# A change to a kernel

A Trainium2 kernel in raw Bass. Each change is traced through the code before it is run; then its result is given, and at the end why.

## The inputs

From the reference program:

~~~python
kernel_name = 'mk_early_fusion_d1_tok_img1024_r4_9833e4'
~~~

The reference program's inputs, by name, type and shape:

~~~text
x: float32 [32, 3, 96, 96]
txt: float32 [32, 32, 256]
L0_tok_W: float32 [768, 256]
L0_tok_b: float32 [256]
L0_tok_cls_token: float32 [1, 1, 256]
L0_tok_pos_embedding: float32 [1, 37, 256]
L0_tok_gamma: float32 [256]
L0_tok_beta: float32 [256]
L0_attn_Wq: float32 [256, 1024]
L0_attn_Wk: float32 [256, 1024]
L0_attn_Wv: float32 [256, 1024]
L0_attn_Wo: float32 [1024, 256]
L0_attn_rel_bias_table: float32 [32, 16]
L0_ffn_gate_w: float32 [256, 8]
L0_ffn_Wu: float32 [8, 256, 64]
L0_ffn_Wv: float32 [8, 256, 64]
L0_ffn_Wo: float32 [8, 64, 256]
~~~

## The kernel

This version passes the check below. Parts that the changes do not touch are left out, as marked.

~~~python
from contextlib import ExitStack
import numpy as np
import concourse.bass as bass
from concourse import mybir
F32 = mybir.dt.float32
F32R = mybir.dt.float32r
ALU = mybir.AluOpType
ACT = mybir.ActivationFunctionType
AX = mybir.AxisListType
P = 128
BATCH, CHAN, IMG, PATCH = 32, 3, 96, 16
SIDE = IMG // PATCH
# ... lines 13 to 15 left out
S = NTOK + NTXT
D = 256
KD = D // P
PDIM = CHAN * PATCH * PATCH
KT = PDIM // P
HEADS, DH = 16, 64
PAIRS = HEADS // 2
HALF = PAIRS // 2
GB = 4
GROUPS = BATCH // GB
COLS = GB * S
RT = 92
TILES = COLS // RT
XTILES = BATCH * NPATCH // P
E, R = 8, 64
# ... lines 31 to 36 left out
KEYS = P // BUCKETS
EPS = 1e-5
SCALE = DH ** -0.5
PIECE = 768
BANKS = 3
# ... lines 42 to 44 left out
def slot_jobs(b, n):
    m = PAIRS * b + n
    f, a, k = b + 1, b, b - 1
    qk = pair_job("q", m + 3) + pair_job("k", m + 3)
    v = pair_job("vback", m + 1) + pair_job("vT", m + 2)
    tok = [("tok", b + 2, 0)] if 1 <= b < XTILES - 2 else []
    early_tok = [("tok", 2, 0)] if b < 0 else []
    xf = [("xf", f, 0), ("xf", f, 1)] if f > 0 else []
# ... lines 53 to 59 stand in the diff
        6: (qk[:1] + [("wT", k, 0)] + qk[1:] + [("mix", k, 0), ("mix", k, 1)],
            v[:1] + [("mix", k, 2)] + v[1:] + [("mix", k, 3)]),
        7: (qk + early_tok, v + [("down", k, 0), ("down", k, 1)]),
    }[n]
    if b == LAST and n == 2:
        second = v
    if b == LAST and n == 3:
        first = [("xb", k, 0), ("xb", k, 1)] + first
# ... lines 68 to 72 left out
TAIL = [("yback", LAST - 1, 0), ("yback", LAST - 1, 1)] + [(kind, LAST, i) for kind, i in (
    ("wob", 0), ("wob", 1), ("aback", 0), ("aback", 1), ("xb", 0), ("xb", 1), ("u", 0), ("logit", 0), ("v", 0), ("u", 1),
    ("v", 1), ("u", 2), ("v", 2), ("wT", 0), ("u", 3), ("v", 3), ("mix", 0), ("mix", 1), ("mix", 2), ("mix", 3))]
START = [("tok", 0, 0), ("tok", 1, 0), ("xf", 0, 0), ("xf", 0, 1)]
# ... lines 77 to 79 left out
SIDED = ("xf", "xb", "logit")
NUMBER = {j: i for i, j in enumerate(ORDER)}
SIDES = {j: i for i, j in enumerate(j for j in ORDER if j[0] in SIDED)}
class Job:
    def __init__(self, kind, g, i):
        self.number = NUMBER[kind, g, i]
        self.bank = self.number % BANKS
        self.before = self.number // BANKS
        self.sided = SIDES.get((kind, g, i), 0) + 1
# ... lines 89 to 104 left out
def build(nc, xp, txt, wtok, btok, cls, pos, posx, gamma, beta, wqkv, wo, table, gatew, wup, wdown, onehot, h0, out):
    with ExitStack() as ctx:
# ... lines 107 to 110 left out
        def sem(name):
# ... lines 112 to 114 left out
        Wtok = sb("Wtok", [P, KT, D])
# ... lines 116 to 121 left out
        ident = sb("ident", [P, P])
        select = sb("select", [P, FT, P], F32R)
        earlier = sb("earlier", [P, E, E])
        minus_half = sb("minus_half", [P, TILES])
# ... lines 126 to 133 left out
        tokx = [sb(f"tokx{i}", [P, D]) for i in range(2)]
        text = sb("text", [P, D])
        xn_tok = [sb(f"xn_tok{i}", [P, D]) for i in range(2)]
        xn_text = sb("xn_text", [P, D])
# ... lines 138 to 140 left out
        ln = {k: dict(st=sb(f"st_{k}", [P, n, 6]), mv=sb(f"mv_{k}", [P, n, 2]), ve=sb(f"ve_{k}", [P, n]),
                      rs=sb(f"rs_{k}", [P, n]), nm=sb(f"nm_{k}", [P, n]))
              for k, n in (("cls", 1), ("clsn", 1), ("tok", 2), ("front", 3), ("back", TILES))}
        Q = [sb(f"Q{i}", [P, COLS]) for i in range(2)]
        K = [sb(f"K{i}", [P, COLS]) for i in range(2)]
        vT = sb("vT", [P, COLS])
        V = [sb(f"V{i}", [S, GB, P]) for i in range(2)]
# ... lines 148 to 151 left out
        PT = sb("PT", [S, 2, COLS])
        ctxT = pair_of("ctxT", [P, PAIRS, COLS])
        aT = sb("aT", [P, KD, COLS])
        wo_part = sb("wo_part", [P, KD, COLS])
# ... lines 156 to 168 left out
        XB = [XB_S[:, 0:KD, :], XB_S[:, KD:FT, :]]
# ... lines 170 to 178 left out
        psS, psT, psC, psD = pb("psS", 2), pb("psT", 2), pb("psC", 1), pb("psD", BANKS)
        table_cleared, affine_consts, cls_consts, table_consts, gate_const = map(
            sem, ("table_cleared", "affine_consts", "cls_consts", "table_consts", "gate_const"))
        wtok_loaded = [sem(f"wtok_loaded{i}") for i in range(2)]
        ones_ready, affine_done, affine_ready, btok_ready = map(
            sem, ("ones_ready", "affine_done", "affine_ready", "btok_ready"))
        bias_done, bias_ready, pos_ready = map(sem, ("bias_done", "bias_ready", "pos_ready"))
        pos_loaded = [sem(f"pos_loaded{i}") for i in range(2)]
        clsn_aggr, clsn_var, clsn_rstd, clsn_ready, clsT_done, clsT_hi, clsT_ready = map(
# ... lines 188 to 193 stand in the diff
        piece_hi, piece_split, gate_hi, gate_split = map(
            sem, ("piece_hi", "piece_split", "gate_hi", "gate_split"))
        dense_done, side_a = sem("dense_done"), sem("side_a")
        taken = [sem(f"bank{i}_taken") for i in range(BANKS)]
        scores_done, scores_summed, max_ready, shifted, exp_done, sum_ready, recip_ready, probs_ready = map(
            sem, ("scores_done", "scores_summed", "max_ready", "shifted", "exp_done", "sum_ready", "recip_ready",
                  "probs_ready"))
        probsT_done, probsT_ready, ctx_done, ctx_hi, ctx_lo = map(
            sem, ("probsT_done", "probsT_ready", "ctx_done", "ctx_hi", "ctx_lo"))
        x_loaded = [sem(f"x_loaded{i}") for i in range(2)]
        tok_gamma, tok_final, txt_copied, text_loaded, stored = map(
            sem, ("tok_gamma", "tok_final", "txt_copied", "text_loaded", "stored"))
        tok_stored = [sem(f"tok_stored{i}") for i in range(2)]
        res_loaded = [sem(f"res_loaded{i}") for i in range(2)]
        ln_aggr, ln_var, ln_rstd, ln_shift, ln_out = ({k: sem(f"{nm}_{k}") for k in ("tok", "front", "back")} for nm in (
            "ln_aggr", "ln_var", "ln_rstd", "ln_shift", "ln_out"))
        top_above, top_same, top_max, top_less, top_first, top_both, top_rank, top_keep, top_kept, top_sum, top_rec = (
            sem(f"top_{k}") for k in ("above", "same", "max", "less", "first", "both", "rank", "keep", "kept", "sum", "rec"))
        logit_exp, gate_whole, gate_rounded, gate_ready, tanh_ready, gated, s_hi, s_lo = map(
            sem, ("logit_exp", "gate_whole", "gate_rounded", "gate_ready", "tanh_ready", "gated", "s_hi", "s_lo"))
# ... lines 214 to 244 left out
        tail_rows_dve, tail_rows_act, tail_lo, tail_down, tail_out = map(
            sem, ("tail_rows_dve", "tail_rows_act", "tail_lo", "tail_down", "tail_out"))
# ... lines 247 to 251 left out
        def _(sp):
            def load_piece(i):
                if i == STAGES:
                    sp.wait_ge(dense_done, Job("tok", 1, 0).number + 1)
# ... lines 256 to 258 left out
            def load_x(t):
                sp.wait_ge(dense_done, Job("tok", 0 if t == 2 else t - 1, 0).number + 1)
                sp.dma_start(xt[0][:], xp[t]).then_inc(x_loaded[0], 16)
            def store_tok(t):
                sp.wait_ge(tok_final, t + 1)
                for img, images_, row, at, count in RUNS[t]:
                    sp.dma_start(h0[img:img + images_, row:row + count, :].rearrange("b s e -> (b s) e") if images_ == 1
                                 else h0[img:img + images_, row:row + count, :],
                                 tokx[t % 2][at:at + images_ * count, :]).then_inc(tok_stored[t % 2], 16)
# ... lines 268 to 359 left out
        def _(pe):
            def three(out_ap, w, x, first, last):
                pe.matmul(out_ap, w[0], x[0], start=first, stop=False)
                pe.matmul(out_ap, w[0], x[1], start=False, stop=False)
                return pe.matmul(out_ap, w[1], x[0], start=False, stop=last)
            def wait_taken(*jobs):
                for job in {job.bank: job for job in jobs}.values():
                    pe.wait_ge(taken[job.bank], job.before + 1)
            def dense(kind, g, i):
                job = Job(kind, g, i)
                ps = psD[:, job.bank, :]
                at_least(pe, taken[job.bank], job.before)
                if kind == "tok":
                    pe.wait_ge(x_loaded[int(g == 1)], 16 if g < 2 else 16 * g)
                    for i, kt in enumerate((3, 4, 5, 0, 1, 2)):
                        if g == 0 and i % 3 == 0:
                            pe.wait_ge(wtok_loaded[kt // 3], 16)
                        mm = pe.matmul(ps[:, 0:D], xt[int(g == 1)][:, kt, :], Wtok[:, kt, :], start=(i == 0),
                                       stop=(i == KT - 1))
                elif kind == "xf":
                    pe.wait_ge(ln_out["front"], 2 * g + 2)
                    for t, rows in enumerate((xn_tok[g % 2], xn_tok[(g + 1) % 2], xn_text)):
                        mm = pe.transpose(ps[:, P * t:P * t + P], rows[:, P * i:P * i + P], ident[:, :])
                elif kind == "xb":
                    pe.wait_ge(ln_out["back"], 2 * g + 2)
                    for t in range(TILES):
                        mm = pe.transpose(ps[:, RT * t:RT * t + RT], xn[:, t, P * i:P * i + P], ident[0:RT, 0:RT])
                elif kind in ("q", "k", "vT"):
# ... lines 388 to 398 stand in the diff
                    wait_taken(Job("vT", g, i))
                    for b in range(GB):
                        mm = pe.transpose(ps[0:S, P * b:P * b + P], vT[:, S * b:S * b + S], ident[:, :])
                elif kind in ("woa", "wob"):
                    first = 0 if kind == "woa" else HALF
                    if g == 0 and i == 0:
                        pe.wait_ge(piece_split, first_wo + (2 if kind == "woa" else 3))
                    for p in range(first, first + HALF):
                        if i == 0:
                            pe.wait_ge(ctx_lo, g * PAIRS + p + 1)
                        mm = three(ps[:, 0:COLS], [w[:, p, P * i:P * i + P] for w in Wo],
                                   [c[:, p, :] for c in ctxT], p == first, p == first + HALF - 1)
                elif kind == "aback":
                    wait_taken(Job("wob", g, 0), Job("wob", g, 1))
                    for t in ((0, 1), (2,))[i]:
                        for k in range(KD):
                            at = D * (t % 2) + P * k
                            mm = pe.transpose(ps[0:RT, at:at + P], aT[:, k, RT * t:RT * t + RT], ident[:, :])
                elif kind == "logit":
                    if g == 0:
                        pe.wait_ge(gate_split, 1)
                    wait_taken(Job("xb", g, 0), Job("xb", g, 1))
                    for t in range(TILES):
                        at = 2 * E * t
                        tok = slice(RT * t, RT * t + RT)
                        for k in range(KD):
                            pe.matmul(ps[0:RT, at:at + 2 * E], XB[0][:, k, tok], Wgate[:, k, :, :],
                                      start=(k == 0), stop=False)
                            mm = pe.matmul(ps[0:RT, at + E:at + 2 * E], XB[1][:, k, tok], Wgate[:, k, 0, :],
                                           start=False, stop=(k == KD - 1))
                elif kind in ("u", "v"):
                    if g == 0 and kind == "u":
                        pe.wait_ge(piece_split, first_up + i + 1)
                    for k in range(KD):
                        mm = three(ps[:, 0:COLS], [w[:, i, int(kind == "v"), k, :] for w in Wup],
                                   [x[:, k, :] for x in XB], k == 0, k == KD - 1)
                elif kind == "wT":
                    pe.wait_ge(gate_ready, g + 1)
                    for t in range(TILES):
                        mm = pe.transpose(ps[0:2 * E, RT * t:RT * t + RT], gate_parts[:, t, :], ident[0:RT, 0:RT])
                elif kind == "mix":
                    if i == 0:
                        pe.wait_ge(select_ready, 1)
                        wait_taken(Job("wT", g, 0))
                    mm = pe.matmul(ps[:, 0:COLS], select[:, i, :], wT[:, :], start=True, stop=True)
                elif kind == "down":
                    if g == 0 and i == 0:
                        pe.wait_ge(piece_split, first_down + 2)
                    for f in range(FT):
                        if i == 0:
                            pe.wait_ge(s_lo, g * FT + f + 1)
                        mm = three(ps[:, 0:COLS], [w[:, f, P * i:P * i + P] for w in Wdown], [x[:, f, :] for x in sT],
                                   f == 0, f == FT - 1)
                elif kind == "yback":
                    wait_taken(Job("down", g, 0), Job("down", g, 1))
                    for t in ((0, 1), (2,))[i]:
                        for k in range(KD):
                            at = D * (t % 2) + P * k
                            mm = pe.transpose(ps[0:RT, at:at + P], aT[:, k, RT * t:RT * t + RT], ident[:, :])
                mm.then_inc(dense_done, 1)
            def scores(m):
                g, p = divmod(m, PAIRS)
                wait_taken(Job("q", g, p), Job("k", g, p))
# ... lines 462 to 464 left out
                for b in range(GB):
                    for h in range(2):
                        r, at = slice(DH * h, DH * h + DH), slice(S * b, S * b + S)
                        mm = pe.matmul(psS[0:S, h, at], Q[m % 2][r, at], K[m % 2][r, at], start=True, stop=True)
                mm.then_inc(scores_done, 1)
            def probs_transposed(m):
                pe.wait_ge(probs_ready, m + 1)
                at_least(pe, probsT_ready, m)
                if m == 0:
                    pe.wait_ge(clsT_ready, 1)
                for h in range(2):
                    for b in range(GB):
                        mm = pe.transpose(psT[0:S, h, S * b:S * b + S], prob[m % 2][:, GB * h + b, :], ident[0:S, 0:S])
                mm.then_inc(probsT_done, 1)
            def context(m):
                wait_taken(Job("vback", *divmod(m, PAIRS)))
                at_least(pe, ctx_lo, m)
                pe.wait_ge(probsT_ready, m + 1)
                for b in range(GB):
                    for h in range(2):
                        r, at = slice(DH * h, DH * h + DH), slice(S * b, S * b + S)
                        mm = pe.matmul(psC[r, 0, at], V[m % 2][:, b, r], PT[:, h, at], start=True, stop=True)
                mm.then_inc(ctx_done, 1)
            def keep_clock(count):
                for _ in range(count):
                    pe.transpose(idle_bank[:, 0:P], ident[:, :], ident[:, :])
            def tail(g):
# ... lines 492 to 495 left out
                for k in range(KD):
                    job = Job("aback", g, k)
                    pe.wait_ge(taken[job.bank], job.before)
                    wait_taken(Job("wob", g, k))
                    for t in range(TILES):
                        mm = pe.transpose(psD[0:RT, job.bank, P * t:P * t + P], aT[:, k, RT * t:RT * t + RT], ident[:, :])
                    mm.then_inc(dense_done, 1)
                keep_clock(30)
                jobs = [Job("xb", g, i) for i in range(KD)]
                for job in jobs:
                    pe.wait_ge(taken[job.bank], job.before)
                for t in range(TILES):
# ... lines 508 to 511 left out
                    for i, job in enumerate(jobs):
                        mm = pe.transpose(psD[:, job.bank, RT * t:RT * t + RT], xn[:, t, P * i:P * i + P], ident[0:RT, 0:RT])
                        if t == TILES - 1:
                            mm.then_inc(dense_done, 1)
                keep_clock(8)
                job = Job("u", g, 0)
                pe.wait_ge(taken[job.bank], job.before)
                for k in range(KD):
                    wait_taken(jobs[k])
                    mm = three(psD[:, job.bank, 0:COLS], [w[:, 0, 0, k, :] for w in Wup], [x[:, k, :] for x in XB],
                               k == 0, k == KD - 1)
                mm.then_inc(dense_done, 1)
                for j in TAIL[TAIL.index(("logit", g, 0)):]:
                    dense(*j)
                keep_clock(4)
                for f in range(FT):
                    low = (s_lo, g * FT + 1) if f == 0 else (tail_lo, f)
                    pe.wait_ge(s_hi, g * FT + f + 1)
                    if f < FT - 1:
                        for t in range(TILES):
                            rows = slice(RT * t, RT * t + RT)
                            pe.matmul(tail_bank[t][0:RT, 0:D], sT[0][:, f, rows], Wdown[0][:, f, :], start=(f == 0), stop=False)
                            pe.matmul(tail_bank[t][0:RT, 0:D], sT[0][:, f, rows], Wdown[1][:, f, :], start=False, stop=False)
                        pe.wait_ge(*low)
                        for t in range(TILES):
                            rows = slice(RT * t, RT * t + RT)
                            pe.matmul(tail_bank[t][0:RT, 0:D], sT[1][:, f, rows], Wdown[0][:, f, :], start=False, stop=False)
                        continue
                    for t in range(TILES):
                        rows = slice(RT * t, RT * t + RT)
                        pe.matmul(tail_bank[t][0:RT, 0:D], sT[0][:, f, rows], Wdown[0][:, f, :], start=False, stop=False)
                        pe.matmul(tail_bank[t][0:RT, 0:D], sT[0][:, f, rows], Wdown[1][:, f, :], start=False, stop=False)
                        if t == 0:
                            pe.wait_ge(*low)
# ... lines 546 to 557 stand in the diff
            pe.wait_ge(affine_ready, 1)
            pe.wait_ge(btok_ready, 1)
            for c in range(-(-S // KEYS)):
                at = KEYS * HEADS * (c % 8)
                mm = pe.matmul(bias_bank[c // 8][0:S, at:at + KEYS * HEADS], onehot_sb[:, S - 1 - KEYS * c:2 * S - 1 - KEYS * c],
                               table_sb, start=True, stop=True)
            mm.then_inc(bias_done, 1)
            pe.wait_ge(clsn_ready, 1)
# ... lines 566 to 574 stand in the diff
                    m = PAIRS * b + n
                    first, second = slot_jobs(b, n)
                    if alive(m + 2):
                        scores(m + 2)
                    if alive(m):
                        context(m)
                    for j in first:
                        dense(*j)
                    if alive(m + 1):
                        probs_transposed(m + 1)
                    for j in second:
                        dense(*j)
            tail(LAST)
        @block.scalar
        def _(act):
            def piece(i):
                act.wait_ge(piece_loaded[i % (STAGES + 1)], 16 * (i // (STAGES + 1) + 1))
                act.copy(pieces[i][1], staged(i)).then_inc(piece_hi, 1)
            def dense(kind, g, i):
                if kind in ("tok", "wob", "aback", "mix", "yback"):
                    return
                job = Job(kind, g, i)
                ps = psD[:, job.bank, :]
                act.wait_ge(dense_done, job.number + 1)
                if kind == "xf":
                    act.copy(images(XT[0][:, i, :])[:, :, 1:NTOK], patch_columns(ps, g))
                    act.copy(images(XT[0][:, i, :])[:, :, NTOK:S], text_columns(ps)).then_inc(side_a, 1)
                elif kind == "xb":
                    act.copy(XB[0][:, i, :], ps[:, 0:COLS]).then_inc(side_a, 1)
                elif kind in ("q", "k"):
                    m = g * PAIRS + i
                    at_least(act, scores_done, m - 1)
                    act.copy((Q if kind == "q" else K)[m % 2][:, :], ps[:, 0:COLS]).then_inc(taken[job.bank], 1)
                elif kind == "vT":
                    act.copy(vT[:, :], ps[:, 0:COLS]).then_inc(taken[job.bank], 1)
                elif kind == "vback":
                    m = g * PAIRS + i
                    at_least(act, ctx_done, m - 1)
                    act.copy(V[m % 2][:, :, :], images(ps[0:S, :])).then_inc(taken[job.bank], 1)
                elif kind == "woa":
                    if g == 0 and i == 0:
                        act.wait_ge(bias_done, 1)
                    act.copy(wo_part[:, i, :], ps[:, 0:COLS]).then_inc(taken[job.bank], 1)
                elif kind == "down":
                    act.copy(aT[:, i, :], ps[:, 0:COLS]).then_inc(taken[job.bank], 1)
                elif kind == "logit":
                    act.copy(logit_a[:], ps[0:RT, 0:2 * E * TILES].rearrange("p (t e) -> p t e", t=TILES)[:, :, 0:E])\
                       .then_inc(side_a, 1)
                elif kind == "u":
                    if i > 0:
                        last = Job("u", g, i - 1)
                        act.wait_ge(taken[last.bank], last.before + 1)
                    act.activation(th[:], ps[:, 0:COLS], ACT.Tanh, scale=0.5).then_inc(tanh_ready, 1)
                elif kind == "v":
                    if i >= 2:
                        act.wait_ge(gated, g * FT + i - 1)
                    act.copy(ffn_v[:, i % 2, :], ps[:, 0:COLS]).then_inc(taken[job.bank], 1)
                elif kind == "wT":
                    act.copy(wT[0:2 * E, :], ps[0:2 * E, 0:COLS]).then_inc(taken[job.bank], 1)
            def high_part(g, t):
                job = Job("mix", g, t)
                act.wait_ge(taken[job.bank], job.before + 1)
# ... lines 637 to 639 left out
                pr = prob[m % 2]
                act.activation(pr[:], pr[:], ACT.Exp, scale=SCALE).then_inc(exp_done, 1)
            def rows_back(g, tiles):
                act.wait_ge(ln_shift["back"], g + 1)
                w = ln["back"]
                for t in tiles:
                    last = act.activation(xn[:, t, :], h_res[g % 2][:, t, :], ACT.Identity,
# ... lines 647 to 653 stand in the diff
            def gate_exp(g):
                act.wait_ge(top_less, g + 1)
                act.activation(gate[:], gate[:], ACT.Exp).then_inc(logit_exp, 1)
            def gate_high_part(g):
                act.wait_ge(gate_whole, g + 1)
                act.copy(gate_hi_part[:], gate_parts[:, :, 0:E]).then_inc(gate_rounded, 1)
            def tail(g):
                rows_back(g, (2,)).then_inc(tail_rows_act, 1)
                for kind, i in (("xb", 0), ("xb", 1), ("u", 0), ("logit", 0), ("v", 0)):
                    dense(kind, g, i)
                gate_exp(g)
                for kind, i in (("u", 1), ("v", 1), ("u", 2)):
                    dense(kind, g, i)
                gate_high_part(g)
                for kind, i in (("v", 2), ("wT", 0), ("u", 3), ("v", 3)):
                    dense(kind, g, i)
                for t in range(FT):
# ... lines 671 to 679 stand in the diff
            act.copy(affine[:].rearrange("p a e -> p (a e)"), psS[:, 0, :]).then_inc(affine_ready, 1)
            act.copy(btok_rows[:], psS[:, 1, 0:D]).then_inc(btok_ready, 1)
            act.copy(wT[:, 0:D], zeros)
            act.copy(wT[:, D:COLS], zeros[:, 0:COLS - D]).then_inc(wT_cleared, 1)
            piece(0)
            act.wait_ge(bias_done, 1)
            for i in range(3):
                lo, hi = 32 * i, min(32 * i + 32, S)
                last = act.activation(bias[:, :, lo:hi], bias_bank[i][0:S, 0:HEADS * (hi - lo)].rearrange("p (k h) -> p h k", h=HEADS),
                                      ACT.Copy, scale=1 / SCALE)
            last.then_inc(bias_ready, 1)
            act.wait_ge(clsT_done, 1)
# ... lines 692 to 702 stand in the diff
                    m = PAIRS * b + n
                    first, second = slot_jobs(b, n)
                    if back and n == 2 and b < LAST:
                        rows_back(b - 1, (0, 1)).then_inc(ln_out["back"], 1)
                    if front and n == 4:
                        rows_front(b + 1, b + 2)
                    if alive(m):
                        act.wait_ge(ctx_done, m + 1)
                        act.copy(ctxT[0][:, m % PAIRS, :], psC[:, 0, 0:COLS]).then_inc(ctx_hi, 1)
                    if (b, n) in split_at:
                        piece(split_at[b, n])
# ... lines 714 to 719 left out
                    for j in first:
                        dense(*j)
                        if back and n == 7:
                            high_part(b - 1, 2 if j[0] == "q" else 3)
                        if waiting and (j[0] == "k" or (j[0], j[2]) == ("xf", 1)):
# ... lines 725 to 728 left out
                    if back and n == 2 and b == LAST:
                        rows_back(b - 1, (0, 1)).then_inc(ln_out["back"], 1)
# ... lines 731 to 746 left out
        def _(dve):
            def lo_part(lo, full, hi):
                return dve.tensor_tensor(lo, full, hi.bitcast(F32), ALU.subtract)
            def piece(i):
                dve.wait_ge(piece_hi, i + 1)
                lo_part(pieces[i][2], staged(i), pieces[i][1]).then_inc(piece_split, 1)
            def dense(kind, g, i):
                if kind in ("q", "k", "vT", "vback", "woa", "v", "wT", "down"):
                    return
                job = Job(kind, g, i)
                ps = psD[:, job.bank, :]
                free = taken[job.bank]
                if kind in SIDED:
                    dve.wait_ge(side_a, job.sided)
                else:
                    dve.wait_ge(dense_done, job.number + 1)
                if kind == "tok":
                    dve.wait_ge(pos_ready, g + 1)
                    if g >= 2:
                        dve.wait_ge(tok_stored[g % 2], 16 * RUNS_UPTO[g - 2])
                        dve.wait_ge(ln_out["front"], 2 * (g - 1))
                    dve.tensor_tensor(tokx[g % 2][:], ps[:, 0:D], pos_of[g], ALU.add).then_inc(free, 1)
                elif kind == "xf":
                    hi, lo = (images(x[:, i, :]) for x in XT)
                    lo_part(lo[:, :, 1:NTOK], patch_columns(ps, g), hi[:, :, 1:NTOK])
                    lo_part(lo[:, :, NTOK:S], text_columns(ps), hi[:, :, NTOK:S]).then_inc(free, 1)
                elif kind == "xb":
                    lo_part(XB[1][:, i, :], ps[:, 0:COLS], XB[0][:, i, :]).then_inc(free, 1)
                elif kind == "wob":
                    first = Job("woa", g, i)
                    dve.wait_ge(taken[first.bank], first.before + 1)
                    dve.tensor_tensor(aT[:, i, :], ps[:, 0:COLS], wo_part[:, i, :], ALU.add).then_inc(free, 1)
                elif kind in ("aback", "yback"):
                    tiles = slice(0, 2) if i == 0 else slice(2, TILES)
                    rows = ps[0:RT, 0:D * (2 - i)].rearrange("p (t e) -> p t e", e=D)
                    res = h_res[g % 2][:, tiles, :]
                    if kind == "aback":
                        dve.wait_ge(res_loaded[g % 2], 16 * (g // 2 + 1))
                        dve.tensor_tensor(res, rows, res, ALU.add).then_inc(free, 1)
                    else:
                        dve.tensor_tensor(y[:, tiles, :], rows, res, ALU.add).then_inc(free, 1)
                elif kind == "logit":
                    dve.tensor_tensor(logit[:], ps[0:RT, 0:2 * E * TILES].rearrange("p (t e) -> p t e", t=TILES)[:, :, E:2 * E],
                                      logit_a[:], ALU.add).then_inc(free, 1)
                elif kind == "u":
                    dve.wait_ge(tanh_ready, g * FT + i + 1)
                    at_least(dve, stored, 16 * g)
                    dve.scalar_tensor_tensor(act_f[:, i, :], th[:], 1.0, ps[:, 0:COLS], ALU.add, ALU.mult).then_inc(free, 1)
                elif kind == "mix":
                    dve.wait_ge(gated, g * FT + i + 1)
                    dve.tensor_tensor(act_f[:, i, :], ps[:, 0:COLS], act_f[:, i, :], ALU.mult).then_inc(free, 1)
            def back_stats(g):
# ... lines 799 to 805 left out
                for i in range(TILES):
                    last = dve.bn_aggr(w["mv"][0:RT, i, :], w["st"][0:RT, i, :])
                last.then_inc(ln_aggr["back"], 1)
                dve.wait_ge(ln_aggr["back"], g + 1)
                dve.tensor_scalar(w["ve"][0:RT, :], w["mv"][0:RT, :, 1], EPS, None, ALU.add).then_inc(ln_var["back"], 1)
            def front_stats(g, tiles):
# ... lines 812 to 818 left out
                for i in sorted({t % 2 for t in tiles}) + [2]:
                    last = dve.bn_aggr(w["mv"][:, i, :], w["st"][:, i, :])
                last.then_inc(ln_aggr["front"], 1)
                dve.wait_ge(ln_aggr["front"], g + 1)
                dve.tensor_scalar(w["ve"][:, :], w["mv"][:, :, 1], EPS, None, ALU.add).then_inc(ln_var["front"], 1)
# ... lines 824 to 831 left out
                dve.tensor_scalar(w["ve"][:, c], w["mv"][:, t % 2, 1:2], EPS, None, ALU.add).then_inc(ln_var["tok"], 1)
            def tok_gamma_rows(t):
                w = ln["tok"]
                dve.scalar_tensor_tensor(tokx[t % 2][:], tokx[t % 2][:], w["mv"][:, t % 2, 0:1], affine[:, 0, :],
                                         ALU.subtract, ALU.mult).then_inc(tok_gamma, 1)
# ... lines 837 to 840 left out
                dve.scalar_tensor_tensor(tokx[t % 2][:], tokx[t % 2][:], w["rs"][:, c], affine[:, 1, :],
                                         ALU.mult, ALU.add).then_inc(tok_final, 1)
# ... lines 843 to 850 left out
                dve.tensor_scalar(w["ve"][0:n, :], w["mv"][0:n, 0, 1:2], EPS, None, ALU.add).then_inc(cls_var, 1)
                dve.wait_ge(affine_ready, 1)
                dve.scalar_tensor_tensor(cls32, cls32, w["mv"][0:n, 0, 0:1], affine[0:n, 0, :],
                                         ALU.subtract, ALU.mult).then_inc(cls_gamma, 1)
            def cls_beta_rows():
                w, n = ln["cls"], BATCH
                dve.wait_ge(cls_rstd, 1)
                dve.wait_ge(cls_gamma, 1)
                dve.scalar_tensor_tensor(cls32, cls32, w["rs"][0:n, :], affine[0:n, 1, :], ALU.mult, ALU.add).then_inc(cls_final, 1)
                w = ln["clsn"]
                dve.wait_ge(cls_final, 1)
                dve.bn_stats(w["st"][0:n, 0, :], cls32)
                dve.drain()
                dve.bn_aggr(w["mv"][0:n, 0, :], w["st"][0:n, 0, :]).then_inc(clsn_aggr, 1)
                dve.wait_ge(clsn_aggr, 1)
                dve.tensor_scalar(w["ve"][0:n, :], w["mv"][0:n, 0, 1:2], EPS, None, ALU.add).then_inc(clsn_var, 1)
            def cls_normal_rows():
                w, n = ln["clsn"], BATCH
                dve.wait_ge(clsn_rstd, 1)
                dve.tensor_scalar(clsn32, cls32, w["mv"][0:n, 0, 0:1], w["rs"][0:n, :], ALU.subtract, ALU.mult)\
                   .then_inc(clsn_ready, 1)
# ... lines 872 to 888 left out
            def top2_both(g):
                dve.wait_ge(top_first, g + 1)
                dve.wait_ge(top_above, g + 1)
                dve.tensor_tensor(above[:], above[:], same[:], ALU.add).then_inc(top_both, 1)
            def top2_rank(g):
                dve.wait_ge(top_both, g + 1)
                dve.tensor_reduce(rank[:], above[:], AX.X, ALU.add).then_inc(top_rank, 1)
            def top2_keep(g):
# ... lines 897 to 900 left out
                dve.tensor_tensor(gate[:], gate[:], keep[:], ALU.mult).then_inc(top_kept, 1)
            def top2_weights(g):
                dve.wait_ge(top_kept, g + 1)
                dve.tensor_reduce(wsum[:], gate[:], AX.X, ALU.add).then_inc(top_sum, 1)
# ... lines 905 to 907 left out
                dve.scalar_tensor_tensor(gate_parts[:, :, 0:E], gate[:], 0.5, wrec[:].unsqueeze(2).to_broadcast((RT, TILES, E)),
                                         ALU.mult, ALU.mult).then_inc(gate_whole, 1)
# ... lines 910 to 912 left out
            def shift_of(kind, g):
                w, n = ln[kind], P if kind == "front" else RT
                dve.wait_ge(ln_rstd[kind], g + 1)
                dve.scalar_tensor_tensor(w["nm"][0:n, :], w["mv"][0:n, :, 0], -1.0, w["rs"][0:n, :],
                                         ALU.mult, ALU.mult).then_inc(ln_shift[kind], 1)
            def rows_back(g, t):
                w = ln["back"]
                return dve.tensor_scalar(xn[:, t, :], h_res[g % 2][:, t, :], w["mv"][0:RT, t, 0:1], w["rs"][0:RT, t:t + 1],
                                         ALU.subtract, ALU.mult)
            def rows_text():
                w = ln["front"]
                dve.tensor_scalar(xn_text[:], text[:], w["mv"][:, 2, 0:1], w["rs"][:, 2:3],
                                  ALU.subtract, ALU.mult).then_inc(ln_out["front"], 1)
            def tail(g):
                res = h_res[g % 2]
                dense("yback", g - 1, 0)
                dense("yback", g - 1, 1)
                dense("wob", g, 0)
                dense("wob", g, 1)
                dve.wait_ge(res_loaded[g % 2], 16 * (g // 2 + 1))
                for k in range(KD):
                    job = Job("aback", g, k)
                    half = res[:, :, P * k:P * k + P]
                    dve.wait_ge(dense_done, job.number + 1)
                    dve.tensor_tensor(half, psD[0:RT, job.bank, 0:P * TILES].rearrange("p (t e) -> p t e", t=TILES), half,
                                      ALU.add).then_inc(taken[job.bank], 1)
                back_stats(g)
                shift_of("back", g)
                for t in range(2):
                    rows_back(g, t).then_inc(tail_rows_dve, 1)
                dense("xb", g, 0)
                dense("xb", g, 1)
                dense("u", g, 0)
                dense("logit", g, 0)
# ... lines 947 to 950 left out
                dense("u", g, 1)
                top2_keep(g)
                top2_weights(g)
                dense("u", g, 2)
                top2_low_part(g)
                dense("u", g, 3)
                for t in range(FT):
                    dense("mix", g, t)
                for t in range(1, FT):
                    dve.wait_ge(s_hi, g * FT + t + 1)
                    lo_part(sT[1][:, t, :], act_f[:, t, :], sT[0][:, t, :]).then_inc(tail_lo, 1)
# ... lines 962 to 1001 stand in the diff
            piece(2)
            dve.wait_ge(masks_made, 4)
            for b in BODIES:
                back, front = 0 <= b - 1 < GROUPS, b + 1 < GROUPS
                tile = b + 2
                for n in SLOTS_OF[b]:
                    m = PAIRS * b + n
# ... lines 1009 to 1011 left out
                    if back and n == 2 and b < LAST:
                        shift_of("back", b - 1)
                        rows_back(b - 1, 2).then_inc(ln_out["back"], 1)
                    if front and n == 4:
                        shift_of("front", b + 1)
                        rows_text()
                    if alive(m + 2):
# ... lines 1019 to 1023 left out
                        dve.tensor_tensor(prob[m % 2][:].rearrange("p (h b) k -> p h b k", h=2),
                                          psS[0:S, :, 0:COLS].rearrange("p h (b k) -> p h b k", b=GB),
                                          bias[:, 2 * p:2 * p + 2, :].unsqueeze(2).to_broadcast((S, 2, GB, S)),
                                          ALU.add).then_inc(scores_summed, 1)
# ... lines 1028 to 1032 left out
                    if back and n == 2 and b == LAST:
                        shift_of("back", b - 1)
                        rows_back(b - 1, 2).then_inc(ln_out["back"], 1)
# ... lines 1036 to 1053 left out
                    if alive(m + 2):
                        dve.wait_ge(exp_done, m + 3)
                        dve.tensor_reduce(sm[m % 2][:], prob[m % 2][:], AX.X, ALU.add).then_inc(sum_ready, 1)
# ... lines 1057 to 1074 left out
        def _(pool):
            def power(kind, g):
                t, n = ln[kind], P if kind == "front" else RT
                pool.wait_ge(ln_var[kind], g + 1)
                pool.tensor_tensor(t["rs"][0:n, :], t["ve"][0:n, :], minus_half[0:n, :], ALU.pow).then_inc(ln_rstd[kind], 1)
            def add_bias(t):
                pool.wait_ge(pos_loaded[int(t == 1)], 16 * (1 if t < 2 else t))
                pool.tensor_tensor(pos_of[t], pos_of[t], btok_rows[:], ALU.add).then_inc(pos_ready, 1)
            def gating(g, t):
                for kind in ("u", "v"):
                    job = Job(kind, g, t)
                    pool.wait_ge(taken[job.bank], job.before + 1)
                pool.tensor_tensor(act_f[:, t, :], act_f[:, t, :], ffn_v[:, t % 2, :], ALU.mult).then_inc(gated, 1)
            def low_part(g, t):
                pool.wait_ge(s_hi, g * FT + t + 1)
                pool.tensor_tensor(sT[1][:, t, :], act_f[:, t, :], sT[0][:, t, :].bitcast(F32), ALU.subtract).then_inc(s_lo, 1)
            pool.memset(ident[:], 0.0).then_inc(masks_ready, 1)
# ... lines 1092 to 1095 left out
            pool.memset(minus_half[:], -0.5).then_inc(half_ready, 1)
            pool.wait_ge(masks_ready, 3)
            pool.affine_select(out=ident[:], in_=ident[:], compare_op=ALU.not_equal, fill=1.0, base=0,
# ... lines 1099 to 1104 left out
            pool.affine_select(out=earlier[:], in_=earlier[:], compare_op=ALU.is_gt, fill=0.0, base=0,
                               pattern=[[1, E], [-1, E]], channel_multiplier=0).then_inc(masks_made, 1)
            def tok_power(t):
                w, c = ln["tok"], slice(t % 2, t % 2 + 1)
                pool.wait_ge(ln_var["tok"], t + 1)
                pool.tensor_tensor(w["rs"][:, c], w["ve"][:, c], minus_half[:, 0:1], ALU.pow).then_inc(ln_rstd["tok"], 1)
            def cls_power(kind, var, rstd):
                pool.wait_ge(var, 1)
# ... lines 1113 to 1126 stand in the diff
                    m = PAIRS * b + n
                    if alive(m + 2):
                        pool.wait_ge(max_ready, m + 3)
                        pr = prob[m % 2]
                        pool.tensor_tensor(pr[:], pr[:], mx[m % 2][:].unsqueeze(2).to_broadcast((S, 2 * GB, S)),
                                           ALU.subtract).then_inc(shifted, 1)
                    if front and n == 3:
                        power("front", b + 1)
                    if front and n == 2:
                        tok_power(b + 2)
# ... lines 1137 to 1143 left out
                    if alive(m + 2):
                        pool.wait_ge(recip_ready, m + 3)
                        pool.tensor_tensor(pr[:], pr[:], rc[m % 2][:].unsqueeze(2).to_broadcast((S, 2 * GB, S)),
                                           ALU.mult).then_inc(probs_ready, 1)
                    if back and n == 1:
                        power("back", b - 1)
# ... lines 1150 to 1158 left out
            power("back", LAST)
# ... lines 1160 to 1205 left out
~~~

## The check

Each version is built for the chip and then run in the instruction-level simulator with its race detector on. The run must end, and the outputs must be finite and agree with the reference within bounds. A version can fail by a data race, a semaphore race, a deadlock, NaN or inf, wrong values, a read of memory that it has not written, or a refusal by the build. The simulator fills memory that was never written with NaN and refuses most reads of bytes that still belong to an earlier tile.

## Change 1, to the kernel above

~~~diff
--- before.py
+++ after.py
@@ -53,7 +53,7 @@
     first, second = {
         0: (qk[:1] + [("yback", k - 1, 0), ("yback", k - 1, 1)] + qk[1:] + [("wob", k, 0)], [("wob", k, 1)] + v),
         1: (qk + [("aback", k, 0), ("aback", k, 1)], tok + v),
-        2: (qk, v + [("xb", k, 0), ("xb", k, 1)]),
+        2: (qk, v[:1] + [("xb", k, 0), ("xb", k, 1)] + v[1:]),
         3: (qk + [("logit", k, 0), ("u", k, 0), ("v", k, 0)], [("u", k, 1), ("v", k, 1)] + v),
         4: (qk + [("u", k, 2), ("v", k, 2)], [("u", k, 3), ("v", k, 3)] + v),
         5: (v + xf + [("woa", a, 0)] + qk, [("woa", a, 1)]),
@@ -188,6 +188,7 @@
             sem, ("clsn_aggr", "clsn_var", "clsn_rstd", "clsn_ready", "clsT_done", "clsT_hi", "clsT_ready"))
         cls_sum, cls_aggr, cls_var, cls_rstd, cls_gamma, cls_final, cls_stored = map(
             sem, ("cls_sum", "cls_aggr", "cls_var", "cls_rstd", "cls_gamma", "cls_final", "cls_stored"))
+        early_aggr, early_var, early_rstd = map(sem, ("early_aggr", "early_var", "early_rstd"))
         masks_ready, masks_made, half_ready, select_ready, wT_cleared = map(
             sem, ("masks_ready", "masks_made", "half_ready", "select_ready", "wT_cleared"))
         piece_loaded = [sem(f"piece_loaded{i}") for i in range(STAGES + 1)]
@@ -388,11 +389,11 @@
                     which = ("q", "k", "vT").index(kind)
                     if g == 0 and kind == "q":
                         pe.wait_ge(piece_split, i + 1)
-                    if i == 0 and kind == "q":
-                        wait_taken(Job("xf", g, 0), Job("xf", g, 1))
-                        if g == 0:
-                            pe.wait_ge(clsT_ready, 1)
+                    if g == 0 and i == 0 and kind == "q":
+                        pe.wait_ge(clsT_ready, 1)
                     for k in range(KD):
+                        if i == 0 and kind == "q":
+                            wait_taken(Job("xf", g, k))
                         mm = three(ps[:, 0:COLS], [w[:, i, which, k, :] for w in Wqkv],
                                    [x[:, k, :] for x in XT], k == 0, k == KD - 1)
                 elif kind == "vback":
@@ -546,12 +547,11 @@
                         pe.matmul(tail_bank[t][0:RT, 0:D], sT[1][:, f, rows], Wdown[0][:, f, :], start=False, stop=True)\
                           .then_inc(tail_down, 1)
             pe.wait_ge(masks_made, 1)
-            keep_clock(10)
+            keep_clock(22)
             pe.wait_ge(ones_ready, 1)
             pe.wait_ge(affine_consts, 16 * 3)
             pe.matmul(psS[:, 0, :], ones[:], affine_row[:, 0:2, :].rearrange("o a e -> o (a e)"), start=True, stop=True)
             pe.matmul(psS[:, 1, 0:D], ones[:], affine_row[:, 2, :], start=True, stop=True).then_inc(affine_done, 1)
-            keep_clock(6)
             dense("tok", 0, 0)
             dense("tok", 1, 0)
             pe.wait_ge(table_consts, 16 * (1 + KEYS))
@@ -566,9 +566,15 @@
             for k in range(KD):
                 mm = pe.transpose(psT[:, 0, BATCH * k:BATCH * k + BATCH], clsn32[:, P * k:P * k + P], ident[0:BATCH, 0:BATCH])
             mm.then_inc(clsT_done, 1)
-            keep_clock(32)
-            dense("xf", 0, 0)
-            dense("xf", 0, 1)
+            keep_clock(20)
+            jobs = [Job("xf", 0, i) for i in range(KD)]
+            for t, rows in ((0, xn_tok[0]), (2, xn_text), (1, xn_tok[1])):
+                pe.wait_ge(ln_out["front"], 2 if t == 1 else 1)
+                for i, job in enumerate(jobs):
+                    mm = pe.transpose(psD[:, job.bank, P * t:P * t + P], rows[:, P * i:P * i + P], ident[:, :])
+                    if t == 1:
+                        mm.then_inc(dense_done, 1)
+            keep_clock(8)
             pe.wait_ge(masks_made, 4)
             for b in BODIES:
                 for n in SLOTS_OF[b]:
@@ -647,7 +653,7 @@
                                           bias=w["nm"][0:RT, t:t + 1], scale=w["rs"][0:RT, t:t + 1])
                 return last
             def rows_front(g, t):
-                act.wait_ge(ln_shift["front"], g + 1)
+                act.wait_ge(ln_shift["front"], g)
                 w = ln["front"]
                 act.activation(xn_tok[t % 2][:], tokx[t % 2][:], ACT.Identity, bias=w["nm"][:, t % 2:t % 2 + 1],
                                scale=w["rs"][:, t % 2:t % 2 + 1]).then_inc(ln_out["front"], 1)
@@ -671,9 +677,9 @@
                     high_part(g, t)
             for i, row in enumerate((gamma, beta, btok)):
                 act.dma_start(affine_row[:, i, :], row.unsqueeze(0)).then_inc(affine_consts, 16)
-            act.dma_start(Wtok[:, 0:3, :], wtok[:, 0:3, :]).then_inc(wtok_loaded[0], 16)
             act.dma_start(cls32, cls[0].partition_broadcast(BATCH)).then_inc(cls_consts, 16)
             act.dma_start(pos32, pos[0].partition_broadcast(BATCH)).then_inc(cls_consts, 16)
+            act.dma_start(Wtok[:, 0:3, :], wtok[:, 0:3, :]).then_inc(wtok_loaded[0], 16)
             act.wait_ge(masks_made, 4)
             act.copy(select[:], select_f).then_inc(select_ready, 1)
             act.wait_ge(affine_done, 1)
@@ -692,11 +698,10 @@
             for k in range(KD):
                 last = act.copy(images(XT[0][:, k, :])[:, :, 0], psT[:, 0, BATCH * k:BATCH * k + GB])
             last.then_inc(clsT_hi, 1)
+            dense("xf", 0, 0)
+            dense("xf", 0, 1)
             piece(1)
             piece(2)
-            rows_front(0, 1)
-            dense("xf", 0, 0)
-            dense("xf", 0, 1)
             for b in BODIES:
                 back, front = 0 <= b - 1 < GROUPS, b + 1 < GROUPS
                 for n in SLOTS_OF[b]:
@@ -962,40 +967,51 @@
                 for t in range(TILES):
                     dve.wait_ge(tail_down, t + 1)
                     dve.tensor_tensor(y[:, t, :], tail_bank[t][0:RT, 0:D], res[:, t, :], ALU.add).then_inc(tail_out, 1)
+            def front_rows(out, rows, i):
+                w = ln["front"]
+                return dve.tensor_scalar(out, rows, w["mv"][:, i, 0:1], w["rs"][:, i:i + 1], ALU.subtract, ALU.mult)
             w = ln["front"]
             dve.wait_ge(cls_consts, 16 * 2)
             cls_gamma_rows()
+            cls_beta_rows()
+            cls_normal_rows()
             dense("tok", 0, 0)
             tok_stats(0)
-            cls_beta_rows()
+            dve.wait_ge(text_loaded, 16)
+            dve.bn_stats(w["st"][:, 2, :], text[:])
             tok_gamma_rows(0)
             tok_beta_rows(0)
             dense("tok", 1, 0)
             tok_stats(1)
-            cls_normal_rows()
-            tok_gamma_rows(1)
             dve.wait_ge(tok_final, 1)
             dve.bn_stats(w["st"][:, 0, :], tokx[0][:])
+            tok_gamma_rows(1)
             tok_beta_rows(1)
-            dve.wait_ge(text_loaded, 16)
-            dve.bn_stats(w["st"][:, 2, :], text[:])
+            dve.drain()
+            for i in (0, 2):
+                last = dve.bn_aggr(w["mv"][:, i, :], w["st"][:, i, :])
+            last.then_inc(early_aggr, 1)
+            dve.wait_ge(early_aggr, 1)
+            for i in (0, 2):
+                last = dve.tensor_scalar(w["ve"][:, i:i + 1], w["mv"][:, i, 1:2], EPS, None, ALU.add)
+            last.then_inc(early_var, 1)
             dve.wait_ge(tok_final, 2)
             dve.bn_stats(w["st"][:, 1, :], tokx[1][:])
             dve.drain()
-            for i in range(3):
-                last = dve.bn_aggr(w["mv"][:, i, :], w["st"][:, i, :])
-            last.then_inc(ln_aggr["front"], 1)
+            dve.bn_aggr(w["mv"][:, 1, :], w["st"][:, 1, :]).then_inc(ln_aggr["front"], 1)
             dve.wait_ge(ln_aggr["front"], 1)
-            dve.tensor_scalar(w["ve"][:, :], w["mv"][:, :, 1], EPS, None, ALU.add).then_inc(ln_var["front"], 1)
-            piece(0)
-            shift_of("front", 0)
-            dve.tensor_scalar(xn_tok[0][:], tokx[0][:], w["mv"][:, 0, 0:1], w["rs"][:, 0:1], ALU.subtract, ALU.mult)
-            rows_text()
+            dve.tensor_scalar(w["ve"][:, 1:2], w["mv"][:, 1, 1:2], EPS, None, ALU.add).then_inc(ln_var["front"], 1)
+            dve.wait_ge(early_rstd, 1)
+            front_rows(xn_tok[0][:], tokx[0][:], 0)
+            front_rows(xn_text[:], text[:], 2).then_inc(ln_out["front"], 1)
             dve.wait_ge(clsT_hi, 1)
             for k in range(KD):
                 last = lo_part(images(XT[1][:, k, :])[:, :, 0], psT[:, 0, BATCH * k:BATCH * k + GB],
                                images(XT[0][:, k, :])[:, :, 0])
             last.then_inc(clsT_ready, 1)
+            dve.wait_ge(ln_rstd["front"], 1)
+            front_rows(xn_tok[1][:], tokx[1][:], 1).then_inc(ln_out["front"], 1)
+            piece(0)
             dense("xf", 0, 0)
             dense("xf", 0, 1)
             piece(1)
@@ -1113,14 +1129,18 @@
                 pool.tensor_tensor(ln[kind]["rs"][0:BATCH, :], ln[kind]["ve"][0:BATCH, :], minus_half[0:BATCH, 0:1],
                                    ALU.pow).then_inc(rstd, 1)
             pool.wait_ge(half_ready, 1)
+            cls_power("cls", cls_var, cls_rstd)
             pool.wait_ge(btok_ready, 1)
             add_bias(0)
-            cls_power("cls", cls_var, cls_rstd)
+            cls_power("clsn", clsn_var, clsn_rstd)
+            tok_power(0)
             add_bias(1)
-            tok_power(0)
-            cls_power("clsn", clsn_var, clsn_rstd)
             tok_power(1)
-            power("front", 0)
+            w = ln["front"]
+            pool.wait_ge(early_var, 1)
+            pool.tensor_tensor(w["rs"][:, 0:3:2], w["ve"][:, 0:3:2], minus_half[:, 0:2], ALU.pow).then_inc(early_rstd, 1)
+            pool.wait_ge(ln_var["front"], 1)
+            pool.tensor_tensor(w["rs"][:, 1:2], w["ve"][:, 1:2], minus_half[:, 0:1], ALU.pow).then_inc(ln_rstd["front"], 1)
             for b in BODIES:
                 back, front = 0 <= b - 1 < GROUPS, b + 1 < GROUPS
                 for n in SLOTS_OF[b]:
~~~

### Trace

**Step 1. Hunks in order.**
- Slot 2: `xb` 0 and 1 move between `v[:1]` (vback) and `v[1:]` (vT). This alters ORDER, job numbers, psD banks and SIDES.
- New semaphores `early_aggr`, `early_var`, `early_rstd`.
- PE `q` with i=0: the `xf` wait is taken per k; `clsT_ready` only for g=0.
- PE prologue: `keep_clock` 10 becomes 22 and the 6 goes.
- PE: `xf` for group 0 is written inline into two psD banks in the order t=0, 2, 1; `keep_clock` 32 becomes 20 plus 8.
- ACT `rows_front`: the wait is `g` instead of `g + 1`.
- ACT: the Wtok DMA moves behind the cls and pos DMAs.
- ACT: `rows_front(0, 1)` is gone; `xf` comes before pieces 1 and 2.
- DVE prologue: reordered, with early statistics for columns 0 and 2 of `ln["front"]`, then column 1; `shift_of("front", 0)` is gone.
- Pool prologue: reordered; `power("front", 0)` is split in two.

**Step 2. Slot 2 order.** The old order was vback, vT, xb0, xb1; the new one is vback(m+1), xb0, xb1, vT(m+2). Does anything in the slot need vT before xb? `vback` needs `Job("vT", g, i)` for m+1, which was made a slot earlier. vT(m+2) is needed by vback(m+2) in slot 3, still later. `xb` waits `ln_out["back"]` 2g+2, and both increments stand at the start of slot 2 on ACT and DVE for b < LAST. Pool's `power("back", b - 1)` is at n == 1. For b == LAST, `second = v` replaces the list, and xb goes to slot 3 as before. All queues use the same list. Numbers stay consecutive: the next slot's q lies three jobs after xb0, whose bank DVE frees in slot 2. No cycle appears. The ACT and DVE lines around the second loop are partly left out.

**Step 3. Per-k wait in q.** At i=0, k=0 waits for xf0 and reads `x[:, 0, :]` of both XT parts. At k=1 it waits for xf1 and reads `x[:, 1, :]`. DVE may meanwhile write `XT[1][:, 1, :]`, which is disjoint. The k and vT jobs with i=0 come after q on PE, behind both waits. For g ≥ 1 the slot 5 list has xf0, xf1, woa, q; q shares xf0's bank, and `at_least(pe, taken[job.bank], job.before)` already covers it. The column 0 bytes are covered by `clsT_ready` once, at g=0.

**Step 4. psD banks of the inline xf.** START numbers are tok0=0, tok1=1, xf0=2, xf1=3; banks 0, 1, 2, 0. xf1 has before=1, and the old code waited `taken[0]` ≥ 1. The new code has no such wait. Can PE overwrite tok0's sums while DVE reads them? The first transpose waits `ln_out["front"]` ≥ 1. That increment is on `front_rows(xn_text...)`, far behind DVE's `dense("tok", 0, 0)`. The skill's TensorE page gives DVE as strict FIFO, and a data chain also exists: tokx[0] is added, scaled (`tok_gamma`, `tok_final`), summarised, then `early_rstd` is awaited. The read is finished. Bank 2 is fresh.

**Step 5. xf contents and counts.** dense would use rows (xn_tok[0], xn_tok[1], xn_text) at 0, 1, 2. The inline pairs are (0, xn_tok[0]), (2, xn_text), (1, xn_tok[1]): the same columns. `dense_done` goes to 3 for xf0 and 4 for xf1, both at t == 1, the last round. ACT waits 3, then 4. Each transpose is complete in itself, so a `first_mm` that clears the bank's bits harms no stored data. While ACT reads bank 2, PE's remaining transpose goes to bank 0.

**Step 6. ln_out, ln_shift, ln_rstd.** `ln_out["front"]` gets 1 with text and 2 with xn_tok[1], both from DVE. tok2 waits 2, and group 1's xf waits 4: the totals hold. Increment 1 covers xn_tok[0], issued just before on the same FIFO engine. `ln_shift["front"]` now gets no increment for group 0; shift for g=1 brings 1, g=4 brings 4, g=7 brings 7. `rows_front(g, ...)` waits g, which matches. `ln_aggr`, `ln_var` and `ln_rstd` for front each get one increment in the prologue, so group 1 still waits 2.

**Step 7. Statistics hazards on DVE.** st[2] and st[0] are written, then `dve.drain()`, then bn_aggr 0 and 2, then the `early_aggr` wait before mv is read. st[1] follows `tok_final` 2, another drain, bn_aggr and the `ln_aggr` wait. `front_rows` reads mv 0 and 2 after `early_rstd`, and mv 1 after `ln_rstd`. bn_stats of tokx[0] waits `tok_final` 1. Each pointer scalar has a completed writer.

**Step 8. Pool against DVE on ve.** Pool reads `w["ve"][:, 0:3:2]`, columns 0 and 2, while DVE may write `w["ve"][:, 1:2]`. Is that a race? The bytes are disjoint: 0-3 and 8-11 against 4-7. The old code likewise let DVE read XT[0] image column 0 with ACT writing columns 1 onward, with no printed order between them, which supports comparison by bytes. Pool writes rs 0 and 2, then rs 1, while DVE reads rs 0 and 2: disjoint again. Shapes are [P,2] with `minus_half[:, 0:2]` from [P,3], and all are SBUF. `half_ready` is awaited before the first use.

**Step 9. Prologue cycle check.** DVE: cls_gamma, cls_beta (Pool's first power), cls_normal (Pool `clsn`, behind add_bias(0)), tok0 (`pos_ready` 1), tok_stats(0), text, beta(0) (Pool tok_power(0)), tok1 (`pos_ready` 2, add_bias(1) directly after), beta(1) (tok_power(1)). Pool's order is cls, bias 0, clsn, tok 0, bias 1, tok 1, early, column 1; each wait on DVE there is met by an earlier DVE step. PE's affine matmuls precede tok, so `affine_ready` needs nothing from DVE. ACT reaches xf after clsT; PE's clsT needs `clsn_ready`, which now comes earlier. DVE's piece(0) needs ACT's piece(0), which lies before the bias copies. No loop.

**Step 10. text_loaded moved.** DVE now waits `text_loaded` before `tok_gamma_rows(0)`, hence before `tok_final` 1. If SP issued the first text load behind `store_tok(0)`, there would be a deadlock. The SP sequence (lines 268 to 359) is left out, so this stays open and is not counted as a finding.

**Step 11. Other places.** ACT's DMA swap keeps each semaphore and count. `keep_clock` writes `idle_bank`, whose definition is left out; the old 32 transposes stood in the same place, after `clsT_done`. The added 8 run before the body's first use. psT is protected by `clsT_ready` in `probs_transposed(0)`. ACT's read of psT ends before DVE's through `clsT_hi`. `rows_front(1, 2)` overwrites xn_tok[0] after ACT has waited `dense_done` 4. Group 1 reuses xn_tok[1] as tile 1, which still holds the same normalised rows. nm is first needed at group 1, and `shift_of` writes it whole.

**Step 12. Weighing.** No printed line shows a fault. The riskiest new access is the xf1 transpose into bank 0 without its `taken` wait; `pe.wait_ge(ln_out["front"], 2 if t == 1 else 1)` closes it. The unseen SP order of the text load is the remaining risk. The forecast is a pass.

Verdict before the run: it passes the check (chance of passing: 82 in 100).

### Result

The version passed the check. It also gave the right result on a Trainium2 chip.

## Why change 1 passed

A near version deadlocked:

~~~text
DeadlockException: Deadlock detected!
simulate(): machine quiescent with 36 timeline(s) still parked — deadlock:
  core 0 I-119: parked on SemWait { wait: SyncWait { sync_type: semaphore, id: 143, ant_name: Some("piece_split"), wait_mode: sem_ge_imm, wait_value: Some(10), wait_reg: None }, receive_overhead_ns: 0 }
  core 0 I-6162: parked on SemWait { wait: SyncWait { sync_type: semaphore, id: 185, ant_name: Some("ln_shift_front"), wait_mode: sem_ge_imm, wait_value: Some(2), wait_reg: None }, receive_overhead_ns: 8 }
[cut]
~~~

From that version to this one:

~~~diff
--- before.py
+++ after.py
@@ -654,5 +654,5 @@
                 return last
             def rows_front(g, t):
-                act.wait_ge(ln_shift["front"], g + 1)
+                act.wait_ge(ln_shift["front"], g)
                 w = ln["front"]
                 act.activation(xn_tok[t % 2][:], tokx[t % 2][:], ACT.Identity, bias=w["nm"][:, t % 2:t % 2 + 1],
@@ -988,4 +988,5 @@
             tok_gamma_rows(1)
             tok_beta_rows(1)
+            dve.drain()
             for i in (0, 2):
                 last = dve.bn_aggr(w["mv"][:, i, :], w["st"][:, i, :])
~~~

The easiest place to break is the count of `ln_shift["front"]`. The change drops `shift_of("front", 0)`, because the prologue now normalises group 0 on DVE through `front_rows` and needs no `nm`. So `shift_of("front", b + 1)` in body 0 gives the first increment, for group 1, and the count after group g's shift is g. ACT's `act.wait_ge(ln_shift["front"], g)` agrees: `rows_front(1, 2)` waits for 1, and group 7 waits for 7.

The near version kept `g + 1`. Its message shows a wait parked on `ln_shift_front` with value 2, which is what `rows_front(1, 2)` asks for when only 1 has come. Likely ACT stands there, so its later `piece` calls never raise `piece_hi`, DVE's `piece_split` stops growing, and the wait for 10 is a consequence.

The rule comes from the code: a wait must count the increments still issued.

The same step adds `dve.drain()` before `bn_aggr` of columns 0 and 2. The VectorE page says a same-engine read after write is not safe by queue order. The message is about the deadlock only; what the missing drain alone would do is not run.

The trace in hindsight. The forecast was right. Step 6 decided it: it recounted `ln_shift["front"]` as 1 for group 1, 4 for group 4 and 7 for group 7 against the new wait on g, exactly what the near version got wrong. Step 7 also covered the other line of the near diff, the drain before `bn_aggr`. Step 1 is false in one point: moving `xb` ahead of `vT` does not alter SIDES, because `vT` is not in `SIDED` and the relative order of the `xf`, `xb` and `logit` jobs stays the same; the forecast does not rest on it.

Step 10 rested on the left-out SP order of the text load; the pass shows that `text_loaded` arrives without a cycle. Step 2 left part of the ACT and DVE loops unseen, and step 11 the definition of `idle_bank`; the pass found no fault in either. Step 12 named the xf1 transpose into bank 0 as the riskiest access; that access is closed by the `ln_out["front"]` wait, though the near version broke on the shift count instead.

To carry over. When a prologue stops giving one of a counting semaphore's increments, recount every later wait on it at the first and last group, as with `ln_shift["front"]` after `shift_of("front", 0)` is removed.
